# A change to a kernel

A Trainium2 kernel in raw Bass. Each change is traced through the code before it is run; then its result is given, and at the end why.

## The inputs

The reference program's inputs, by name, type and shape:

~~~text
x: float32 [4, 256, 128]
ctx_1024: float32 [4, 1601, 128]
mask_1x1xSxS2_if1: int32 [1, 1, 256, 1601]
g_xattn: float32 [1]
g_ffn: float32 [1]
L0_xattn_W_Q: float32 [128, 128]
L0_xattn_W_K: float32 [128, 128]
L0_xattn_W_V: float32 [128, 128]
L0_xattn_W_T: float32 [128, 128]
L0_ffn_w1: float32 [8, 512, 128]
L0_ffn_w2: float32 [8, 128, 256]
L0_ffn_router_w: float32 [8, 128]
~~~

## The kernel

This version passes the check below. Parts that the changes do not touch are left out, as marked.

~~~python
from contextlib import ExitStack
import numpy as np
import concourse.bass as bass
from concourse import mybir
FP32, BF16 = mybir.dt.float32, mybir.dt.bfloat16
I32, U32 = mybir.dt.int32, mybir.dt.uint32
ALU, ACT, AX = mybir.AluOpType, mybir.ActivationFunctionType, mybir.AxisListType
P = 128
B, S, D = 4, 256, 128
SK = 1601
H, DH = 16, 8
E, INTER = 8, 256
QH = 4
NQ = H // QH
QT = S // P
KT = -(-SK // P)
TAIL = SK - (KT - 1) * P
PARTS = 3
ROWS = PARTS * PARTS * DH
NEG = ROWS
KR = ROWS + PARTS
BANK = 512
CH = -(-SK // BANK)
CW = [min(BANK, SK - c * BANK) for c in range(CH)]
CHUNKS = QT * (QH * (CH - 1) + 1)
STEPS = (KT + 1) // 2
SLOTS = QH * (STEPS - 1) + QH // 2
QUADS = [(t, c) for t in range(QT) for c in range(CH - 1)] + [(t, CH - 1) for t in range(QT)]
QUAD_SET = [(i + 1) % 2 for i in range(len(QUADS))]
LEAD = 12
RING, SPARE_BANK = 5, 6
RAMP = 10
TILES = INTER // P
NT = E * TILES
CTX = 2
HW = DH + 1
HELD = 3
VW = 32
EPS = 1e-5
MASKED = -float(2 ** 100)
SCALE = 1.0 / float(np.sqrt(DH))
S_OCOPY, S_OTR, S_ONORM = 3, 8, 9
S_VALUES, S_NEGATE, S_MTR = 4, 15, 17
FIRST_LATER = 3
S_HT, S_HTCOPY, S_PROJ, S_X1, S_RSTD, S_XN, S_XNTR, S_XNCOPY, S_ROUTE, S_TOP = 11, 12, 14, (14, 15, 16), 17, 19, 21, 21, 23, (23, 24, 25)
S_EXPO = 1
LATE_UNIT = (B - 1) * NQ + NQ - 1
S_PICK_WEIGHT = (0, 1, 1, 2)
S_HOTS, S_RANK, S_POS, S_SCATTER = 0, 2, (3, 4), 5
S_SUMS = (4, 5, 6, 7, 8)
S_Y_PLACES = (4, 5, 6, 7, 8)
S_NEG_LOAD = 18
FIRST_LOADS = {13: "ww", 19: "rrr", 20: "w", 21: "rrr", 23: "w", 24: "rrr", 25: "rr"}
SPARSE = B - 1
PICKS = 2
COLS = PICKS * QT
MOST = SPARSE * S // P
NS = SPARSE * S * PICKS // P - 1 + E - 1 + 1
ROW_TILES = E * MOST + E - 1
ZERO_PIECES = 5
ZERO_AT = [(2, 13), (2, 19), (3, 13), (3, 19), (4, 8)]
ZERO_FILL = (2, 10)
WW = 2 * INTER + TILES * D
W_BUFS, ROW_BUFS, XT_BUFS, Y_BUFS = 4, 11, 2, 4
FIRST_SPARSE = (B - 1) * NQ + 1
CHAIN_UNIT = B * NQ
SPARSE_AT = [(FIRST_SPARSE, 23, 25, 26, 28, 6),
             (FIRST_SPARSE + 1, 0, 2, 3, 5, 6), (FIRST_SPARSE + 1, 4, 6, 7, 10, 6), (FIRST_SPARSE + 1, 7, 9, 10, 14, 6),
             (FIRST_SPARSE + 1, 12, 14, 15, 18, 6), (FIRST_SPARSE + 1, 16, 18, 19, 22, 6), (FIRST_SPARSE + 1, 20, 22, 23, 26, 6),
             (FIRST_SPARSE + 1, 24, 26, 27, 30, 6),
             (FIRST_SPARSE + 2, 2, 4, 5, 10, 3), (FIRST_SPARSE + 2, 5, 7, 8, 12, 4), (FIRST_SPARSE + 2, 8, 10, 11, 14, 6),
             (FIRST_SPARSE + 2, 10, 13, 14, 17, 3), (FIRST_SPARSE + 2, 13, 16, 17, 20, 4), (FIRST_SPARSE + 2, 16, 19, 20, 23, 6),
             (FIRST_SPARSE + 2, 19, 22, 23, 27, 3),
             (CHAIN_UNIT, 1, 3, 5, 12, 4), (CHAIN_UNIT, 3, 9, 10, 16, 3), (CHAIN_UNIT, 9, 15, 17, 19, 2), (CHAIN_UNIT, 15, 18, 20, 22, 3)]
LAST_SCATTERS = 1
LATE_SCORES = 3
def at_slot(u, s):
    return (u, s) if s < SLOTS else (u + 1, s - SLOTS)
TURN_AT, UP_AT, GATE_AT, DOWN_AT = ([at_slot(row[0], row[k]) for row in SPARSE_AT] for k in range(1, 5))
TILE_BANK = [row[5] for row in SPARSE_AT]
FIRST_CHAIN_DOWN = 9
WEIGH_AFTER = (9, 12, 15)
PIECE_SLOTS = (4, 7, 12, 14, 21)
PIECES = ([("Q", 0, 0), ("V", 1, 0), ("V", 1, 1), ("Q", 0, 1), ("V", 1, 2), ("V", 1, 3)] + [("K", 1, i) for i in range(CH)]
          + [(kind, b, i) for b, kinds in ((2, "VK"), (3, "KV")) for i in range(CH) for kind in kinds])
AHEAD, AHEAD_COMMON = 7, 2
assert NS == 19 and {len(a) for a in (TURN_AT, UP_AT, GATE_AT, DOWN_AT)} == {NS}
def hold(eng, sem, n):
    if n > 0:
        eng.wait_ge(sem, n)
class Chain:
    def __init__(self, eng, sem, start=0):
        self.eng, self.sem, self.n = eng, sem, start
    def link(self, ins):
        ins.then_inc(self.sem, 1)
        self.n = self.n + 1
        self.eng.wait_ge(self.sem, self.n)
def following(b, q, by=1):
    return (b + (q + by) // NQ, (q + by) % NQ)
def chunk_rows(n):
    t, r = divmod(n, QH * (CH - 1) + 1)
    if r < QH * (CH - 1):
        return t, [r % QH], r // QH
    return t, list(range(QH)), CH - 1
def chunk_at(g):
    return 1 + g // CHUNKS, g % CHUNKS
def chunks_in(n):
    first = n + min(LEAD, (n + 1) // 2)
    last = n + 1 + min(LEAD, (n + 2) // 2)
    return [g for g in range(first, last) if g < CHUNKS * (B * NQ - 1)]
def neg_slot(u, s):
    return s + (FIRST_LATER if u == 0 else 0)
def wide_ring(n):
    b, q = divmod(n // SLOTS, NQ)
    return 0 < b < B - 1 and q > 0
def ring_tables():
    banks, before = {}, {}
    latest = {i: ("quad", len(QUADS)) for i in range(RING)}
    latest[SPARE_BANK] = None
    oldest = [SPARE_BANK] + list(range(RING))
    for n in range(B * NQ * SLOTS):
        allowed = list(range(RING if n < SLOTS * LATE_UNIT else LATE_SCORES)) + ([SPARE_BANK] if wide_ring(n) else [])
        for kind, m in [("scores", n)] + [("chunk", g) for g in chunks_in(n)]:
            bank = [i for i in oldest if i in allowed][0]
            oldest.remove(bank)
            oldest.append(bank)
            banks[kind, m] = bank
            before[kind, m] = latest[bank]
            latest[bank] = (kind, m + 1)
    return banks, before
def piece_at(slot):
    u, s = divmod(slot, SLOTS)
    if s not in PIECE_SLOTS or u < 0:
        return None
    n = AHEAD + u * len(PIECE_SLOTS) + PIECE_SLOTS.index(s)
    return n if n < len(PIECES) else None
def row_piece(n):
    return sum(kind != "V" for kind, _, _ in PIECES[:n])
def piece_after(kind, b):
    return 1 + max(n for n, what in enumerate(PIECES) if what[0:2] == (kind, b))
def sparse_at(table, u, s):
    return [i for i, at in enumerate(table) if at == (u, s)]
def next_slot(at):
    return (at[0], at[1] + 1) if at[1] + 1 < SLOTS or at[0] == CHAIN_UNIT else (at[0] + 1, 0)
COPY_AT = [next_slot(at) for at in DOWN_AT]
STORE_AT = [next_slot(at) for at in COPY_AT]
def by_dve(at):
    return at[0] == LATE_UNIT
def copies(table, n):
    return sum(not by_dve(at) for at in table[:n]), sum(by_dve(at) for at in table[:n])
def wait_copies(eng, sems, table, n):
    for one, count in zip(sems, copies(table, n)):
        hold(eng, one, count)
def downs_before(u, s):
    return sum(at < (u, s) for at in DOWN_AT if at[0] < CHAIN_UNIT or at[1] < FIRST_CHAIN_DOWN)
def turned_aside(i):
    return TURN_AT[i][0] < LATE_UNIT
def turns_before(u, s):
    return sum(turned_aside(i) and at < (u, s) for i, at in enumerate(TURN_AT))
def visit(u):
    return 2 if NQ <= u <= FIRST_SPARSE else 4
def value_tiles(u, s):
    found = []
    for back in (1, 0):
        n = visit(u - back)
        at = [n // 2 * QH * (t // n + 1) + 1 for t in range(KT - 1)] + [SLOTS + 2]
        found = found + [(back, t) for t in range(KT) if at[t] == back * SLOTS + s]
    return found
def block_kernel(nc, x, ctxT, mask, g_x, g_f, W_Q, W_K, W_V, W_T, w12, rT, out):
    es = ExitStack()
    sb = lambda name, shape, dt: es.enter_context(nc.sbuf_tensor(name, shape, dt))
    ps = lambda name, dt=FP32: es.enter_context(nc.psum_tensor(name, [P, BANK * 4 // (2 if dt == BF16 else 4)], dt))
    sem = lambda name: es.enter_context(nc.semaphore(name))
    with es:
        k_parts_dram = nc.dram_tensor("k_parts", [B, H, PARTS, DH, SK], BF16).ap()
        slot_x = nc.dram_tensor("slot_x", [ROW_TILES * P, D], FP32).ap()
        slot_y = nc.dram_tensor("slot_y", [NS * P, D], FP32).ap()
        q_parts_dram = nc.dram_tensor("q_parts", [H, PARTS, PARTS, DH, B * S], BF16).ap()
        wq, wk, wv, wt = (sb(n, [P, D], FP32) for n in ("wq", "wk", "wv", "wt"))
        w2 = sb("w2", [P, E, TILES, D], FP32)
        wr = sb("wr", [P, E], FP32)
        gates = sb("gates", [P, 2], FP32)
        gate_t = sb("gate_t", [P, 2], FP32)
        ctx_in = sb("ctx_in", [P, CTX, SK], FP32)
        masked_q = sb("masked_q", [P, QT, SK], BF16)
        ones_row = sb("ones_row", [PARTS, SK], BF16)
        most_masked = sb("most_masked", [1, 1], FP32)
        any_masked = sb("any_masked", [1, 1], I32)
        ident = sb("ident", [P, P], FP32)
        ident_b = sb("ident_b", [P, P], BF16)
        ident_neg = sb("ident_neg", [P, P], BF16)
        ones_col = sb("ones_col", [P, 1], BF16)
        iota_i = sb("iota_i", [P, E], I32)
        iota_f = sb("iota_f", [P, E], FP32)
        minus_half = sb("minus_half", [P, B * QT], FP32)
        stats = sb("stats", [P, B * QT, 6], FP32)
        meanvar = sb("meanvar", [P, B * QT, 2], FP32)
        rstd = sb("rstd", [P, B * QT], FP32)
        split0 = sb("split0", [P, PARTS, SK], BF16)
        q_split = sb("q_split", [P, PARTS, B * S], BF16)
        new_rows = sb("new_rows", [P, 2, BANK], FP32)
        wq_unit = sb("wq_unit", [P, D], FP32)
        key_words = [sb(f"keys{i}", [P, QH * SK // 2], FP32) for i in range(NQ)]
        keys = [words[:, :].bitcast(BF16).rearrange("p (j k) -> p j k", k=SK) for words in key_words]
        queries = [sb(f"queries{i}", [P, QH, S], BF16) for i in range(NQ)]
        values = sb("values", [P, B, KT, D], FP32)
        value_t = [sb(f"value_t{i}", [P, KT, QH, HW], FP32) for i in range(2)]
        probs = sb("probs", [P, HELD * QH, 2 * S], FP32)
        probs_tail = sb("probs_tail", [P, QH // 2, 2 * S], FP32)
        chunk_max = sb("chunk_max", [P, 2, QT, QH, CH], FP32)
# ... lines 211 to 290 left out
        banks = es.enter_context(nc.psum_tensor("banks", [P, 8 * BANK], FP32))
        bank = [banks[:, i * BANK:(i + 1) * BANK] for i in range(8)]
# ... lines 293 to 297 left out
        slot_bank = lambda i: bank[TILE_BANK[i]]
        turn_bank = lambda i: down_bank if turned_aside(i) else slot_bank(i)
        y_bank = lambda i: down_bank if DOWN_AT[i] < (CHAIN_UNIT, FIRST_CHAIN_DOWN) else fill_down[i % len(fill_down)]
        key_banks, value_banks, ahead_banks = bank[0:4], [bank[4], bank[5], bank[5], bank[6]], bank[0:4]
        xnT_banks, q_unit_bank, q_rows_bank, count_bank = [bank[7], bank[1]], bank[2], bank[3], bank[4]
# ... lines 303 to 330 left out
        out_copied, out_T, out_step, heads_ready = sem("out_copied"), sem("out_T"), sem("out_step"), sem("heads_ready")
# ... lines 332 to 342 left out
        rank_ready, place_step, rank_used, place_ready = sem("rank_ready"), sem("place_step"), sem("rank_used"), sem("place_ready")
        scattered, table_step, table_ready = sem("scattered"), sem("table_step"), sem("table_ready")
        shift_step, y_place_ready, short_ready = sem("shift_step"), sem("y_place_ready"), sem("short_ready")
        pick_step, picks_ready = sem("pick_step"), sem("picks_ready")
        ld_slot_w = [sem(f"ld_slot_w{i}") for i in range(W_BUFS)]
        ld_rows = [sem(f"ld_rows{i}") for i in range(ROW_BUFS)]
        rows_turned, y_ready = sem("rows_turned"), sem("y_ready")
# ... lines 350 to 355 left out
        def _(sp):
            x_rows = x.rearrange("b (t p) d -> p (b t) d", p=P)
            out_rows = out.rearrange("b (t p) d -> b p t d", p=P)
            def load_keys(b, q):
                for c in range(PARTS):
                    rows = slice(c * PARTS * DH, (c + 1) * PARTS * DH)
                    sp.dma_start(keys[q][rows, :, :],
                                 k_parts_dram[b, q::NQ].rearrange("j p d k -> (p d) j k")).then_inc(ld_unit[q], 16)
            def load_queries(b, q):
                sp.dma_start(queries[q][0:ROWS, :, :],
                             q_parts_dram[q::NQ, :, :, :, b * S:(b + 1) * S].rearrange("j c p d t -> (c p d) j t")
                             ).then_inc(ld_unit[q], 16)
            def load_unit(b, q):
                load_keys(b, q)
                load_queries(b, q)
            def load_neg(u):
                sp.wait_ge(neg_rows_ready, u + 1)
                for p in range(PARTS):
                    sp.dma_start(queries[u % NQ][NEG + p:NEG + p + 1, :, :],
                                 neg_rows[p * QH:(p + 1) * QH, :]).then_inc(neg_in, 16)
            def store_keys(b):
                sp.wait_ge(row_cut, 2 + CH * b)
                for p in range(PARTS):
                    sp.dma_start(k_parts_dram[b, :, p], splits[b % 2][:, p, :]).then_inc(k_stored[b % 2], 16)
            half = 2 * BANK
            sp.dma_start(xs[:, :, :], x_rows).then_inc(ld_x, 16)
            sp.dma_start(wk[:, :], W_K).then_inc(ld_wk, 16)
            sp.dma_start(ctx_in[:, 0, 0:half], ctxT[0, :, 0:half]).then_inc(ld_ctx[0], 16)
            sp.dma_start(ctx_in[:, 0, half:SK], ctxT[0, :, half:SK]).then_inc(ld_ctx_end, 16)
            sp.dma_start(wq[:, :], W_Q).then_inc(ld_wq, 16)
            sp.dma_start(wv[:, :], W_V).then_inc(ld_wv, 16)
            for t in range(QT):
                sp.dma_start(mask_in[:, t, 0:SK], mask.rearrange("(t p) k -> p t k", p=P)[:, t, :]).then_inc(ld_mask[t], 16)
            sp.dma_start(gates[:, 0:1], g_x.rearrange("(o g) -> o g", o=1).broadcast_to([P, 1])).then_inc(ld_gates, 16)
            sp.dma_start(gates[:, 1:2], g_f.rearrange("(o g) -> o g", o=1).broadcast_to([P, 1])).then_inc(ld_gates, 16)
            sp.wait_ge(rows_ready, 1)
            for i in range(NQ):
                sp.dma_start(keys[i][NEG:KR, :, :], ones_row[:, None, :].broadcast_to([PARTS, QH, SK])
                             ).then_inc(ones_rows, 16)
            sp.dma_start(ctx_in[:, 1, :], ctxT[1]).then_inc(ld_ctx[1], 16)
            for p, made in enumerate((k_hi, k_mid, k_lo)):
                sp.wait_ge(made, CH)
                sp.dma_start(k_parts_dram[0, :, p], split0[:, p, :]).then_inc(k_stored[0], 16)
            sp.wait_ge(k_stored[0], 16 * PARTS)
            load_keys(0, 0)
            sp.wait_ge(q_stored, 16 * PARTS * PARTS)
            load_queries(0, 0)
            load_unit(0, 1)
            sp.wait_ge(neg_rows_ready, 1)
            for p in range(1, PARTS):
                sp.dma_start(queries[0][NEG + p:NEG + p + 1, :, :], neg_rows[p * QH:(p + 1) * QH, :]).then_inc(neg_in, 16)
            sp.wait_ge(neg_in, 16 * PARTS)
            sp.wait_ge(v_ready, CH)
            sp.dma_start(ctx_in[:, 0, :], ctxT[2]).then_inc(ld_ctx[2], 16)
            load_unit(0, 2)
            sp.wait_ge(row_cut, 2)
            for c in range(PARTS):
                for p in range(PARTS):
                    sp.dma_start(q_parts_dram[:, c, p, :, S:B * S], q_split[:, c, S:B * S]).then_inc(q_rest_stored, 16)
            def begin(u):
                if u == 1:
                    load_unit(0, 3)
                    store_keys(1)
                    sp.wait_ge(piece_ready, piece_after("K", 1))
                    sp.dma_start(ctx_in[:, 1, :], ctxT[3]).then_inc(ld_ctx[3], 16)
                if u >= 2 and u + 2 < B * NQ:
                    b, q = divmod(u + 2, NQ)
                    sp.wait_ge(scores_ready, SLOTS * (u - 1))
                    if q == 0:
                        sp.wait_ge(k_stored[b % 2], 16 * PARTS * (1 + b // 2))
                    if u == 2:
                        sp.wait_ge(q_rest_stored, 16 * PARTS * PARTS)
                    load_unit(b, q)
                if u == 3:
                    store_keys(2)
                    store_keys(3)
                if u == 2:
                    sp.wait_ge(mask_used, QT)
                    sp.dma_start(w1[:, :, :], w12[:, :, 0:2 * INTER].rearrange("e p i -> p e i")).then_inc(ld_fw, 16)
                    sp.dma_start(w2[:, :, :, :], w12[:, :, 2 * INTER:WW].rearrange("e p (t h) -> p e t h", h=D)).then_inc(ld_fw, 16)
                    sp.dma_start(wt[:, :], W_T).then_inc(ld_fw, 16)
                    sp.dma_start(wr[:, :], rT).then_inc(ld_fw, 16)
            def load_slot_weights(i):
                expert = sp.value_load(expert_i[0:1, i:i + 1], min_val=0, max_val=E - 1)
                sp.dma_start(w_slots[:, i % W_BUFS, :], w12[bass.ds(expert, 1), :, :].rearrange("e p w -> p (e w)")
                             ).then_inc(ld_slot_w[i % W_BUFS], 16)
            def load_rows(i):
                row = sp.value_load(row_i[0:1, i:i + 1], min_val=0, max_val=(ROW_TILES - 1) * P)
                sp.dma_start(rows_in[:, i % ROW_BUFS, :], slot_x[bass.ds(row, P), :]).then_inc(ld_rows[i % ROW_BUFS], 16)
            def store_y(i):
                wait_copies(sp, y_copied, COPY_AT, i + 1)
                sp.dma_start(slot_y[i * P:(i + 1) * P, :], y_rows[:, i % Y_BUFS, :]).then_inc(y_stored[i % Y_BUFS], 16)
            def sparse_slot(u, s):
                if u == FIRST_SPARSE and s in FIRST_LOADS:
                    if s == min(FIRST_LOADS):
                        sp.wait_ge(scores_ready, SLOTS * FIRST_SPARSE)
                        sp.wait_ge(table_ready, 2)
                    done = "".join(what for at, what in FIRST_LOADS.items() if at < s)
                    for n, what in enumerate(FIRST_LOADS[s]):
                        i = done.count(what) + FIRST_LOADS[s][:n].count(what)
                        if what == "w":
                            load_slot_weights(i)
                            continue
                        if i == 0:
                            sp.wait_ge(scattered, 16 * SPARSE * COLS)
                        load_rows(i)
                for i in sparse_at(UP_AT, u, s):
                    if i + ROW_BUFS < NS:
                        sp.wait_ge(rows_turned, i + 1)
                        load_rows(i + ROW_BUFS)
                for i in sparse_at(COPY_AT, u, s):
                    if i + W_BUFS < NS:
                        sp.wait_ge(y_ready, i + 1)
                        load_slot_weights(i + W_BUFS)
                for i in sparse_at(STORE_AT, u, s):
                    store_y(i)
            def units(b, tail, attn, last):
                for q in range(NQ):
                    u = NQ * b + q
                    if q == 0 and tail:
                        hold(sp, var_ready, b - 1)
                        if b == 1:
                            sp.wait_ge(k_stored[1], 16 * PARTS * 2)
                        sp.dma_start(x_b[:, :, :], x[b - 1].rearrange("(t p) d -> p t d", p=P)).then_inc(x_b_in, 16)
                    if attn:
                        begin(u)
                    for s in range(SLOTS):
                        if (u, s) in ZERO_AT:
                            n = ZERO_AT.index((u, s))
                            sp.wait_ge(zeros_ready, 1)
                            sp.dma_start(slot_x.rearrange("(p r) d -> p (r d)", p=P).rearrange("p (n k) -> p n k", n=ZERO_PIECES)[:, n, :],
                                         zeros).then_inc(zeros_stored, 16)
                        if u <= CHAIN_UNIT:
                            sparse_slot(u, s)
                        if s == S_NEG_LOAD and attn and not (last and q == NQ - 1):
                            load_neg(u + 1)
            units(0, False, True, False)
            units(1, True, True, False)
            for b in range(2, B - 1):
                units(b, True, True, False)
            units(B - 1, True, True, True)
            units(B, True, False, True)
            for b in range(B):
                if b < SPARSE:
                    sp.wait_ge(merged, b + 1)
                else:
                    sp.wait_ge(down_used, E)
                sp.dma_start(out_rows[b], x1s[:, b, :, :]).then_inc(out_stored, 16)
            sp.wait_ge(out_stored, 16 * B)
        @block.gpsimd
        def _(pool):
            nc.gpsimd.memset(minus_half[:, :], -0.5).then_inc(const_ready, 1)
            nc.gpsimd.memset(ident[:, :], 0.0).then_inc(zeroed, 1)
            nc.gpsimd.memset(ident_b[:, :], 0.0).then_inc(zeroed, 1)
            nc.gpsimd.memset(ident_neg[:, :], 0.0).then_inc(zeroed, 1)
            pool.wait_ge(zeroed, 3)
            for m, fill in ((ident, 1.0), (ident_b, 1.0), (ident_neg, MASKED)):
                nc.gpsimd.affine_select(out=m[:, :], in_=m[:, :], compare_op=ALU.not_equal, fill=fill, base=0,
                                        pattern=[[-1, P]], channel_multiplier=1).then_inc(ident_ready, 1)
            def load_values(b, q):
                i = q % 2
                nc.gpsimd.tensor_copy(value_t[i][:, 0:KT - 1, :, 0:DH],
                                      values[:, b, 0:KT - 1, :].rearrange("p t (j r d) -> p t j r d", r=NQ, d=DH)[:, :, :, q, :]
                                      ).then_inc(values_ready, 1)
                nc.gpsimd.tensor_copy(value_t[i][0:TAIL, KT - 1, :, 0:DH],
                                      values[0:TAIL, b, KT - 1, :].rearrange("p (j r d) -> p j r d", r=NQ, d=DH)[:, :, q, :]
                                      ).then_inc(values_ready, 1)
            nc.gpsimd.memset(wq_unit[:, :], 0.0).then_inc(wq_zeroed, 1)
            nc.gpsimd.memset(ones_col[:, :], 1.0).then_inc(const_ready, 1)
            nc.gpsimd.iota(iota_i[:, :], pattern=[[1, E]], base=0, channel_multiplier=0).then_inc(const_ready, 1)
# ... lines 526 to 532 left out
            nc.gpsimd.tensor_tensor(rstd[:, :], rstd[:, :], minus_half[:, :], ALU.pow).then_inc(rstd_ready, 1)
            def split(rows, part, sem, at):
                steps = Chain(pool, sem, at)
                steps.link(nc.gpsimd.tensor_copy(part[0], rows))
                steps.link(nc.gpsimd.tensor_tensor(rows, rows, part[0], ALU.subtract))
                steps.link(nc.gpsimd.tensor_copy(part[1], rows))
                return nc.gpsimd.tensor_tensor(part[2], rows, part[1], ALU.subtract)
            def split_rows(n):
                kind, b, c = PIECES[n]
                m = row_piece(n)
                pool.wait_ge(piece_out, n + 1)
                if kind == "K":
                    parts, cols, w = splits[b % 2], slice(c * BANK, c * BANK + CW[c]), CW[c]
                    if c == 0:
                        hold(pool, k_stored[b % 2], 16 * PARTS * (b // 2))
                else:
                    parts, cols = q_split, slice(S + c * BANK, min(S + (c + 1) * BANK, B * S))
                    w = cols.stop - cols.start
                split(new_rows[:, m % 2, 0:w], [parts[:, p, cols] for p in range(PARTS)], cut_step, 3 * m).then_inc(row_cut, 1)
# ... lines 552 to 562 left out
            def negate(b, q):
                u = NQ * b + q
                pool.wait_ge(max_ready, u + 1)
                hold(pool, neg_T, u)
                steps = Chain(pool, neg_step, 4 * u)
                part = [neg_parts[:, :, p, :] for p in range(PARTS)]
                steps.link(nc.gpsimd.tensor_scalar(neg_max[:, :, :], row_max[:, :, :], -1.0, None, ALU.mult))
                steps.link(nc.gpsimd.tensor_copy(part[0], neg_max[:, :, :]))
                steps.link(nc.gpsimd.tensor_tensor(neg_rest[:, :, :], neg_max[:, :, :], part[0], ALU.subtract))
                steps.link(nc.gpsimd.tensor_copy(part[1], neg_rest[:, :, :]))
                nc.gpsimd.tensor_tensor(part[2], neg_rest[:, :, :], part[1], ALU.subtract).then_inc(neg_parts_ready, 1)
            def sparse_constants():
                steps = Chain(pool, sparse_const_step)
                nc.gpsimd.memset(ones_sq[:, :], 1.0)
                nc.gpsimd.memset(prior[:, :, :], 0.0)
                steps.link(nc.gpsimd.memset(below[:, :], 1.0))
                steps.link(nc.gpsimd.memset(upto[:, :, :], 0.0))
                for e in range(E):
                    nc.gpsimd.memset(upto[:, e, 0:e + 1], 1.0)
                nc.gpsimd.iota(tile_i[:, :], pattern=[[1, NS]], base=0, channel_multiplier=0)
                nc.gpsimd.affine_select(out=below[:, :], in_=below[:, :], compare_op=ALU.is_gt, fill=0.0, base=0,
                                        pattern=[[1, P]], channel_multiplier=-1).then_inc(sparse_consts, 1)
            def add_prior(b):
                if b == SPARSE:
                    return
                pool.wait_ge(hots_ready, b)
                steps = Chain(pool, prior_step, (COLS - 1) * (b - 1))
                src = prior[:, b - 1, :]
                for c in range(COLS):
                    ins = nc.gpsimd.tensor_tensor(prior[:, b, :], src, hots[:, b - 1, c, :], ALU.add)
                    if c < COLS - 1:
                        steps.link(ins)
                    src = prior[:, b, :]
                ins.then_inc(prior_ready, 1)
            def scatter(b, cols):
                pool.wait_ge(place_ready, b)
                pool.wait_ge(zeros_stored, 16 * ZERO_PIECES)
                for c in cols:
                    i = COLS * (b - 1) + c
                    nc.gpsimd.indirect_dma_start(slot_x[:, :], bass.IndirectOffsetOnAxis(ap=place_i[:, i:i + 1], axis=0),
                                                 xn2[:, c % QT, :], None).then_inc(scattered, 16)
            def table():
                pool.wait_ge(table_step, 2)
# ... lines 606 to 618 left out
            def pick():
                pool.wait_ge(y_place_ready, 1)
                for i in range(Y_BUFS):
                    pool.wait_ge(y_stored[i], 16 * len(range(i, NS, Y_BUFS)))
                for b in range(SPARSE):
                    for c in range(COLS):
                        i = COLS * b + c
                        nc.gpsimd.indirect_dma_start(y_picked[:, i, :], None, slot_y[:, :],
                                                     bass.IndirectOffsetOnAxis(ap=y_place[:, i:i + 1], axis=0)
                                                     ).then_inc(picked[b], 16)
            def merge(b):
                steps = Chain(pool, merge_step, b)
                x1 = x1s[:, b, :, :]
                for k in range(PICKS):
                    pool.wait_ge(weighed, PICKS * b + k + 1)
                    i = COLS * b + k * QT
                    last = nc.gpsimd.tensor_tensor(x1, x1, y_picked[:, i:i + QT, :], ALU.add)
                    if k < PICKS - 1:
                        steps.link(last)
                last.then_inc(merged, 1)
# ... lines 639 to 645 left out
            def units(b, tail, attn, last):
                for q in range(NQ):
                    u = NQ * b + q
                    more = attn and not (last and q == NQ - 1)
                    for s in range(SLOTS):
# ... lines 651 to 666 left out
                        if tail and q == 1 and b <= SPARSE and s == S_SCATTER:
                            scatter(b, range(COLS - LAST_SCATTERS if b == SPARSE else COLS))
                            add_prior(b)
                        if (u, s) == ZERO_FILL:
# ... lines 671 to 687 left out
        def _(act):
# ... lines 689 to 693 left out
            def v_copy(b, g, src):
                w, tiles = (P, slice(4 * g, 4 * g + 4)) if g < CH - 1 else (TAIL, slice(KT - 1, KT))
                return nc.scalar.copy(values[0:w, b, tiles, :], src[0:w, 0:(tiles.stop - tiles.start) * D].rearrange(
                    "p (t n) -> p t n", n=D))
            def first_values(g):
                act.wait_ge(v_ready, g + 1)
                v_copy(0, g, value_banks[g]).then_inc(v_copied, 1)
            def second_part(c):
                cols = slice(c * BANK, c * BANK + CW[c])
                act.wait_ge(k_rest, c + 1)
                nc.scalar.copy(split0[:, 1, cols], key_rest[:, cols]).then_inc(k_mid, 1)
# ... lines 705 to 715 left out
            def piece_copy(n, src):
                kind, b, c = PIECES[n]
                act.wait_ge(piece_ready, n + 1)
                if kind == "V":
                    v_copy(b, c, src).then_inc(piece_out, 1)
                    return
                m = row_piece(n)
                hold(act, row_cut, m - 1)
                w = CW[c] if kind == "K" else min(BANK, (B - 1) * S - c * BANK)
                nc.scalar.copy(new_rows[:, m % 2, 0:w], src[:, 0:w]).then_inc(piece_out, 1)
            def exponentials(b, q, s):
                n = NQ * SLOTS * b + SLOTS * q + s
                act.wait_ge(scores_ready, n + 1)
                if s % QH == 0:
# ... lines 730 to 732 left out
                    elif t < HELD:
                        hold(act, pv_done, KT * (u - 1) + 2 * (STEPS - 1 - HELD + t + 1))
                    else:
                        act.wait_ge(pv_done, KT * u + 2 * (t - HELD + 1))
                if s < QH * (STEPS - 1):
                    nc.scalar.activation(probs[:, s % (HELD * QH), :], ring[ring_bank["scores", n]][:, :], ACT.Exp,
                                         scale=SCALE).then_inc(probs_ready, 1)
                else:
                    nc.scalar.activation(probs_tail[0:TAIL, s % QH, :], ring[ring_bank["scores", n]][0:TAIL, :], ACT.Exp,
                                         scale=SCALE).then_inc(probs_ready, 1)
            def neg_copy(b, q):
                act.wait_ge(neg_T, NQ * b + q + 1)
                hold(act, neg_in, 16 * PARTS * (NQ * b + q))
                nc.scalar.copy(neg_rows[:, :], down_b[0:PARTS * QH, 0:S]).then_inc(neg_rows_ready, 1)
# ... lines 747 to 755 left out
            def tanh_tile(g, bank):
                act.wait_ge(up_ready, g + 1)
                hold(act, inner_ready, g - 1)
                nc.scalar.activation(th[:, g % 2, :], bank[:, 0:S], ACT.Tanh, scale=0.5).then_inc(th_ready, 1)
            def weigh(b):
                act.wait_ge(picks_ready, 1)
                act.wait_ge(picked[b], 16 * COLS)
                for k in range(PICKS):
                    for t in range(QT):
                        y = y_picked[:, COLS * b + k * QT + t, :]
                        last = nc.scalar.activation(y, y, ACT.Copy, scale=pick_w[:, b, t, k:k + 1])
                    last.then_inc(weighed, 1)
            def rows_copy(i):
                act.wait_ge(rows_turned, i + 1)
                hold(act, up_ready, i + 1 - XT_BUFS)
                nc.scalar.copy(rows_T[:, i % XT_BUFS, :], turn_bank(i)[:, 0:P]).then_inc(rows_T_ready[0], 1)
            def y_copy(i):
                act.wait_ge(y_ready, i + 1)
                hold(act, y_stored[i % Y_BUFS], 16 * (i // Y_BUFS))
                nc.scalar.copy(y_rows[:, i % Y_BUFS, :], y_bank(i)[:, 0:D]).then_inc(y_copied[0], 1)
            def units(b, tail, attn, last):
                for q in range(NQ):
                    u = NQ * b + q
                    for s in range(SLOTS):
# ... lines 780 to 798 left out
                        if tail and q == 1 and s == S_EXPO:
                            act.wait_ge(rel_ready, b)
                            nc.scalar.activation(expo[:, b - 1, :, :], rel[:, b - 1, :, :], ACT.Exp).then_inc(expo_ready, 1)
                        for i in sparse_at(COPY_AT, u, s):
                            if not by_dve((u, s)):
                                y_copy(i)
# ... lines 805 to 820 left out
        def _(dve):
# ... lines 822 to 824 left out
            for i in range(B * QT):
                dve.wait_ge(ln_step, B * QT + i if i else B * QT)
                nc.vector.bn_aggr(meanvar[:, i, :], stats[:, i, :]).then_inc(ln_step, 1)
            dve.wait_ge(wq_zeroed, 1)
# ... lines 829 to 835 left out
            def masks(t):
                dve.wait_ge(ld_mask[t], 16)
                nc.vector.tensor_scalar(masked_q[:, t, :], mask_in[:, t, 0:SK], 0, None, ALU.is_equal).then_inc(mask_used, 1)
            def xnT_copy(g):
                dve.wait_ge(xnT_ready, g + 1)
                nc.vector.tensor_copy(xnT[:, g * BANK:(g + 1) * BANK], xnT_banks[g][:, :]).then_inc(xnT_copied, 1)
# ... lines 842 to 847 left out
            def row_maxima(u):
                hold(dve, neg_parts_ready, u)
                nc.vector.reduce_max(row_max[:, :, :], chunk_max[:, u % 2, :, :, :], axis=AX.X).then_inc(max_ready, 1)
# ... lines 851 to 860 left out
            def chunk(g):
# ... lines 862 to 865 left out
                if len(heads_in) == 1:
                    dst, src = chunk_max[:, u % 2, t, heads_in[0], c:c + 1], src[:, 0:CW[c]]
                else:
                    dst, src = chunk_max[:, u % 2, t, :, c], src[:, 0:QH * CW[c]].rearrange("p (j k) -> p j k", k=CW[c])
                nc.vector.reduce_max(dst, src, axis=AX.X).then_inc(chunk_used, 1)
# ... lines 871 to 877 left out
            def normalise(u, q):
                dve.wait_ge(out_T, u + 1)
                steps = Chain(dve, out_step, u)
                src = down_bank[:, 0:S].rearrange("p (t j c) -> p t j c", t=QT, j=QH)
                steps.link(nc.vector.reciprocal(denom[:, :, :], src[:, :, :, DH]))
                if q == 0:
                    hold(dve, hT_ready, u // NQ)
                dst = heads[:, :, :].rearrange("p t (j r d) -> p t j r d", r=NQ, d=DH)[:, :, :, q, :]
                nc.vector.tensor_tensor(dst, src[:, :, :, 0:DH], denom[:, :, :, None].broadcast_to([P, QT, QH, DH]),
                                        ALU.mult).then_inc(heads_ready, 1)
# ... lines 888 to 905 left out
            def norm2(b):
                dve.wait_ge(rstd2_ready, b)
                hold(dve, scattered, 16 * COLS * min(b - 1, SPARSE))
                x1 = x1s[:, b - 1, :, :]
                for t in range(QT):
                    last = nc.vector.tensor_scalar(xn2[:, t, :], x1[:, t, :], meanvar2[:, t, 0:1], rstd2[:, t:t + 1],
                                                   ALU.subtract, ALU.mult)
                last.then_inc(xn2_ready, 1)
# ... lines 914 to 932 left out
            def find_hots(b):
                iota = iota_f[:, None, :].broadcast_to([P, QT, E])
                for k in range(PICKS):
                    last = nc.vector.tensor_tensor(hots[:, b - 1, k * QT:(k + 1) * QT, :], iota,
                                                   top_f[:, :, k:k + 1].broadcast_to([P, QT, E]), ALU.is_equal)
                last.then_inc(hots_ready, 1)
# ... lines 939 to 951 left out
            def rows_copy(i):
                dve.wait_ge(rows_turned, i + 1)
                hold(dve, up_ready, i + 1 - XT_BUFS)
                nc.vector.tensor_copy(rows_T[:, i % XT_BUFS, :], slot_bank(i)[:, 0:P]).then_inc(rows_T_ready[1], 1)
            def y_copy(i):
                dve.wait_ge(y_ready, i + 1)
                hold(dve, y_stored[i % Y_BUFS], 16 * (i // Y_BUFS))
                nc.vector.tensor_copy(y_rows[:, i % Y_BUFS, :], y_bank(i)[:, 0:D]).then_inc(y_copied[1], 1)
# ... lines 960 to 975 left out
            def table_sums(step):
                if step == 2:
                    dve.wait_ge(table_step, 4)
                    nc.vector.tensor_tensor(passed[:, :, :], ends[0:1, None, :].broadcast_to([1, NS, E]),
                                            tile_f[:, :, None].broadcast_to([1, NS, E]), ALU.is_le).then_inc(table_step, 1)
                    return
                target, src, after = ((tiles_of[:, :], full[:, :, :], 1), (ends[:, :], ends_in[:, :, :], 3), None,
                                      (expert_f[:, :], passed[:, :, :], 5), (row_f[:, :], passed_short[:, :, :], 6))[step]
                dve.wait_ge(table_step, after)
                if step == 4:
                    dve.wait_ge(short_ready, 2)
                nc.vector.reduce_sum(target, src, axis=AX.X).then_inc(table_step, 1)
# ... lines 988 to 1021 left out
            def gate_tile(g, bank):
                dve.wait_ge(th_ready, g + 1)
                hold(dve, inner_ready, g - 1)
                gated = (gated0, gated1)[g % 2]
                steps = Chain(dve, gated_step, g)
                steps.link(nc.vector.scalar_tensor_tensor(gated[:, :], th[:, g % 2, :], 1.0, bank[:, 0:S],
                                                          ALU.add, ALU.mult))
                before = g - 4
                hold(dve, y_ready, min(before + 1, NS))
                hold(dve, down_ready, (before - NS) // TILES + 1 if before >= NS else 0)
                nc.vector.tensor_tensor(inner[:, g % 4, :], gated[:, :], bank[:, S:2 * S], ALU.mult).then_inc(inner_ready, 1)
            def add_expert(e, bank):
                dve.wait_ge(down_ready, e + 1)
                hold(dve, down_used, e)
                x1 = x1s[:, B - 1, :, :]
                for t in range(QT):
                    last = nc.vector.scalar_tensor_tensor(x1[:, t, :], bank[:, t * D:(t + 1) * D],
                                                          combine[:, t, e:e + 1], x1[:, t, :], ALU.mult, ALU.add)
                last.then_inc(down_used, 1)
            def units(b, tail, attn, last):
                for q in range(NQ):
                    u = NQ * b + q
                    for s in range(SLOTS):
# ... lines 1045 to 1058 left out
                        if tail and attn and q == 1:
# ... lines 1060 to 1063 left out
                            if b == SPARSE and s in S_SUMS:
                                table_sums(S_SUMS.index(s))
                        if u == LATE_UNIT and s in S_Y_PLACES:
                            y_places(S_Y_PLACES.index(s))
                        for step, at in enumerate(S_PICK_WEIGHT):
                            if (u, s) == (LATE_UNIT, at):
                                pick_weights(step)
                        for i in sparse_at(COPY_AT, u, s):
                            if by_dve((u, s)):
                                y_copy(i)
# ... lines 1074 to 1098 left out
        def _(pe):
            def project_values(b, g, dst):
                for t in range(4 * g, min(4 * g + 4, KT)):
                    w = P if t < KT - 1 else TAIL
                    v = nc.tensor.matmul(dst[0:w, (t % 4) * D:(t % 4 + 1) * D],
                                         ctx_in[:, b % CTX, t * P:t * P + w], wv[:, :], start=True, stop=True)
                return v
            def project_keys(b, c, dst):
                return nc.tensor.matmul(dst[:, 0:CW[c]], wk[:, :], ctx_in[:, b % CTX, c * BANK:c * BANK + CW[c]],
                                        start=True, stop=True)
            def project(n, dst):
                kind, b, i = PIECES[n]
                if b:
                    pe.wait_ge(ld_ctx[b], 16)
                if kind == "Q":
                    cols = slice(S + i * BANK, min(S + (i + 1) * BANK, B * S))
                    return nc.tensor.matmul(dst[:, 0:cols.stop - cols.start], wq[:, :], xnT[:, cols], start=True, stop=True)
                return project_keys(b, i, dst) if kind == "K" else project_values(b, i, dst)
            def quad(i):
                t, c = QUADS[i]
# ... lines 1119 to 1129 left out
            def neg_transpose(b, q):
                u = NQ * b + q
                pe.wait_ge(neg_parts_ready, u + 1)
                for t in range(QT):
                    last = nc.tensor.transpose(down_b[0:PARTS * QH, t * P:(t + 1) * P],
                                               neg_parts[:, t, :, :].rearrange("p c j -> p (c j)"), ident_b[:, :])
                last.then_inc(neg_T, 1)
            def transpose_x(g):
                for i in range(4 * g, 4 * g + 4):
                    pe.wait_ge(xn_ready, i + 1)
                    last = nc.tensor.transpose(xnT_banks[g][:, (i % 4) * P:(i % 4 + 1) * P], xn[:, i, :], ident[:, :])
                last.then_inc(xnT_ready, 1)
# ... lines 1142 to 1184 left out
            def attention(with_mask):
                def ring_free(kind, n):
                    if ring_before[kind, n] is None:
                        return
                    earlier, count = ring_before[kind, n]
                    pe.wait_ge({"scores": probs_ready, "chunk": chunk_used, "quad": quad_used}[earlier], count)
# ... lines 1191 to 1205 left out
                def scores(b, q, s):
# ... lines 1207 to 1211 left out
                    for i in range(2):
                        j, t = (s % QH, 2 * (s // QH) + i) if s < QH * (STEPS - 1) else (2 * (s % QH) + i, KT - 1)
                        w = P if t < KT - 1 else TAIL
                        dst = slot_bank[0:w, i * S:(i + 1) * S]
                        last = nc.tensor.matmul(dst, keys[q][0:KR, j, t * P:t * P + w], queries[q][0:KR, j, :],
# ... lines 1217 to 1222 left out
                def piece(n):
                    hold(pe, piece_out, n)
                    project(n, up_bank).then_inc(piece_ready, 1)
                def probs_v(u, q, kt):
                    pe.wait_ge(probs_ready, SLOTS * u + min(QH * (kt // 2 + 1), SLOTS))
                    if kt == 0:
                        pe.wait_ge(values_ready, 2 * (u + 1))
                        hold(pe, out_copied, u)
                    w = P if kt < KT - 1 else TAIL
                    for j in range(QH):
                        if kt < KT - 1:
                            p = probs[:, QH * (kt // 2 % HELD) + j, (kt % 2) * S:(kt % 2 + 1) * S]
                        else:
                            p = probs_tail[0:w, j // 2, (j % 2) * S:(j % 2 + 1) * S]
                        last = nc.tensor.matmul(pv_bank[32 * j:32 * j + HW, 0:S], value_t[q % 2][0:w, kt, j, :], p,
                                                start=kt == 0, stop=kt == KT - 1)
                    last.then_inc(pv_done, 1)
                def down_bank_free(b, tail, q, s, attn, last):
                    u = NQ * b + q
                    hold(pe, heads_ready, (u if s > S_OTR else u - 1) if attn or q == 0 else NQ * b)
                    if attn:
                        pe.wait_ge(neg_rows_ready, u + 2 if s > neg_slot(u, S_MTR) and not (last and q == NQ - 1) else u + 1)
                    if tail:
                        hold(pe, rank_used, min(SPARSE, b if q > 1 or q == 1 and s > S_RANK else b - 1))
                        wait_copies(pe, y_copied, COPY_AT, downs_before(u, s))
                        wait_copies(pe, rows_T_ready, TURN_AT, turns_before(u, s))
                        if q == 0 and s > S_ROUTE or q > 0:
# ... lines 1250 to 1252 left out
                def rank(b):
                    pe.wait_ge(sparse_consts, 1)
                    hold(pe, prior_ready, b - 1)
                    pe.wait_ge(hots_ready, b)
                    spread = lambda src, n: src[:, None, :].broadcast_to([P, n, E])
                    dst = lambda c, n: down_bank[:, c * E:(c + n) * E].rearrange("p (c e) -> p c e", e=E)
                    nc.tensor.matmul(dst(0, COLS + 1), ones_sq[:, :], spread(prior[:, b - 1, :], COLS + 1), start=True, stop=False)
                    for c in range(COLS):
                        nc.tensor.matmul(dst(c + 1, COLS - c), ones_sq[:, :], spread(hots[:, b - 1, c, :], COLS - c),
                                         start=False, stop=False)
                    nc.tensor.matmul(dst(0, COLS), below[:, :], hots[:, b - 1, :, :], start=False, stop=True).then_inc(rank_ready, 1)
                def slot_bank_free(i):
                    used = [n for n in range(i) if TILE_BANK[n] == TILE_BANK[i]]
                    if used:
                        pe.wait_ge(inner_ready, used[-1] + 1)
                    elif TILE_BANK[i] < RING:
                        pe.wait_ge(probs_ready, SLOTS * TURN_AT[i][0])
                        pe.wait_ge(chunk_used, CHUNKS * (B * NQ - 1))
                def turn_rows(i):
                    pe.wait_ge(ld_rows[i % ROW_BUFS], 16 * (i // ROW_BUFS + 1))
                    if not turned_aside(i):
                        slot_bank_free(i)
                    nc.tensor.transpose(turn_bank(i)[:, 0:P], rows_in[:, i % ROW_BUFS, :], ident[:, :]).then_inc(rows_turned, 1)
                def slot_up(i):
                    if turned_aside(i):
                        slot_bank_free(i)
                    wait_copies(pe, rows_T_ready, TURN_AT, i + 1)
                    pe.wait_ge(ld_slot_w[i % W_BUFS], 16 * (i // W_BUFS + 1))
                    for m in range(4):
                        last = nc.tensor.matmul(slot_bank(i)[:, m * P:(m + 1) * P], w_slots[:, i % W_BUFS, m * P:(m + 1) * P],
                                                rows_T[:, i % XT_BUFS, :], start=True, stop=True)
                    last.then_inc(up_ready, 1)
                def slot_down(i):
                    pe.wait_ge(inner_ready, i + 1)
                    if y_bank(i) is not down_bank:
                        wait_copies(pe, y_copied, COPY_AT, i + 1 - len(fill_down))
                    for m in range(TILES):
                        last = nc.tensor.matmul(y_bank(i)[:, 0:D], inner[:, i % 4, m * P:(m + 1) * P],
                                                w_slots[:, i % W_BUFS, 2 * INTER + m * D:2 * INTER + (m + 1) * D],
                                                start=m == 0, stop=m == TILES - 1)
                    last.then_inc(y_ready, 1)
                def expert_up(n, banks):
                    e, i = n // TILES, n % TILES
                    hold(pe, inner_ready, NS + max(0, n + 1 - len(banks)))
                    if n == 0:
                        pe.wait_ge(xn2T_copied, B)
                    for k in range(2):
                        last = nc.tensor.matmul(banks[n % len(banks)][:, k * S:(k + 1) * S], w1[:, e, k * INTER + i * P:k * INTER + (i + 1) * P],
                                                xn2Ts[B % 2][:, :], start=True, stop=True)
                    last.then_inc(up_ready, 1)
                def expert_down(e, bank):
                    pe.wait_ge(inner_ready, NS + TILES * (e + 1))
                    for t in range(QT):
                        for i in range(TILES):
                            last = nc.tensor.matmul(bank[:, t * D:(t + 1) * D],
                                                    inner[:, (NS + TILES * e + i) % 4, t * P:(t + 1) * P], w2[:, e, i, :],
                                                    start=i == 0, stop=i == TILES - 1)
                    last.then_inc(down_ready, 1)
# ... lines 1311 to 1339 left out
                def units(b, tail, attn, last):
                    for q in range(NQ):
                        u = NQ * b + q
                        for s in range(SLOTS):
# ... lines 1344 to 1350 left out
                            for back, kt in value_tiles(u, s):
                                if before if back else attn:
                                    probs_v(u - back, (q - back) % NQ, kt)
                            if s == S_OTR and before:
# ... lines 1355 to 1367 left out
                            if s == S_RANK and q == 1 and tail and b <= SPARSE:
                                down_bank_free(b, tail, q, s, attn, last)
                                rank(b)
                            for i in sparse_at(DOWN_AT, u, s):
                                if y_bank(i) is down_bank:
                                    down_bank_free(b, tail, q, s, attn, last)
# ... lines 1374 to 1394 left out
                def last_down(e):
                    hold(pe, down_used, e + 1 - len(down_banks))
                    if e == 0:
                        pe.wait_ge(rel_ready, B)
                    if e == 1:
                        wait_copies(pe, y_copied, COPY_AT, NS)
                    expert_down(e, down_banks[e % len(down_banks)])
                for n in range(NT):
# ... lines 1403 to 1410 left out
def kernel(**inputs):
# ... lines 1412 to 1432 left out
    args = [nc.dram_tensor(k, v.shape, mybir.dt.from_np(v.dtype), kind="ExternalInput").ap() for k, v in arrays.items()]
    out = nc.dram_tensor("out", (B, S, D), FP32, kind="ExternalOutput").ap()
# ... lines 1435 to 1438 left out
~~~

## The check

Each version is built for the chip and then run in the instruction-level simulator with its race detector on. The run must end, and the outputs must be finite and agree with the reference within bounds. A version can fail by a data race, a semaphore race, a deadlock, NaN or inf, wrong values, a read of memory that it has not written, or a refusal by the build. The simulator fills memory that was never written with NaN and refuses most reads of bytes that still belong to an earlier tile.

## Change 1, to the kernel above

~~~diff
--- before.py
+++ after.py
@@ -64,9 +64,9 @@
 W_BUFS, ROW_BUFS, XT_BUFS, Y_BUFS = 4, 11, 2, 4
 FIRST_SPARSE = (B - 1) * NQ + 1
 CHAIN_UNIT = B * NQ
-SPARSE_AT = [(FIRST_SPARSE, 23, 25, 26, 28, 6),
-             (FIRST_SPARSE + 1, 0, 2, 3, 5, 6), (FIRST_SPARSE + 1, 4, 6, 7, 10, 6), (FIRST_SPARSE + 1, 7, 9, 10, 14, 6),
-             (FIRST_SPARSE + 1, 12, 14, 15, 18, 6), (FIRST_SPARSE + 1, 16, 18, 19, 22, 6), (FIRST_SPARSE + 1, 20, 22, 23, 26, 6),
+SPARSE_AT = [(FIRST_SPARSE, 24, 26, 27, 30, 6),
+             (FIRST_SPARSE + 1, 2, 4, 5, 8, 6), (FIRST_SPARSE + 1, 6, 8, 9, 11, 6), (FIRST_SPARSE + 1, 9, 11, 12, 15, 6),
+             (FIRST_SPARSE + 1, 13, 15, 16, 19, 6), (FIRST_SPARSE + 1, 17, 19, 20, 22, 6), (FIRST_SPARSE + 1, 20, 22, 23, 26, 6),
              (FIRST_SPARSE + 1, 24, 26, 27, 30, 6),
              (FIRST_SPARSE + 2, 2, 4, 5, 10, 3), (FIRST_SPARSE + 2, 5, 7, 8, 12, 4), (FIRST_SPARSE + 2, 8, 10, 11, 14, 6),
              (FIRST_SPARSE + 2, 10, 13, 14, 17, 3), (FIRST_SPARSE + 2, 13, 16, 17, 20, 4), (FIRST_SPARSE + 2, 16, 19, 20, 23, 6),
@@ -142,7 +142,7 @@
     return [i for i, at in enumerate(table) if at == (u, s)]
 def next_slot(at):
     return (at[0], at[1] + 1) if at[1] + 1 < SLOTS or at[0] == CHAIN_UNIT else (at[0] + 1, 0)
-COPY_AT = [next_slot(at) for at in DOWN_AT]
+COPY_AT = [at if at[0] < LATE_UNIT else next_slot(at) for at in DOWN_AT]
 STORE_AT = [next_slot(at) for at in COPY_AT]
 def by_dve(at):
     return at[0] == LATE_UNIT
@@ -441,6 +441,8 @@
                              ).then_inc(ld_slot_w[i % W_BUFS], 16)
             def load_rows(i):
                 row = sp.value_load(row_i[0:1, i:i + 1], min_val=0, max_val=(ROW_TILES - 1) * P)
+                if i == 0:
+                    sp.wait_ge(scattered, 16 * SPARSE * COLS)
                 sp.dma_start(rows_in[:, i % ROW_BUFS, :], slot_x[bass.ds(row, P), :]).then_inc(ld_rows[i % ROW_BUFS], 16)
             def store_y(i):
                 wait_copies(sp, y_copied, COPY_AT, i + 1)
@@ -456,8 +458,6 @@
                         if what == "w":
                             load_slot_weights(i)
                             continue
-                        if i == 0:
-                            sp.wait_ge(scattered, 16 * SPARSE * COLS)
                         load_rows(i)
                 for i in sparse_at(UP_AT, u, s):
                     if i + ROW_BUFS < NS:
~~~

### Trace

1. The diff, hunk by hunk.
 - `SPARSE_AT` rows 0 to 6: new turn/up/gate/down slots, with the bank still 6. This moves writes to `down_bank` (turns, y) and `bank[6]`, the `rows_T`, `inner` and `y_rows` copies, and SP's loads.
 - `COPY_AT`: downs before `LATE_UNIT` are copied in the down's own slot; `STORE_AT` follows.
 - `load_rows`: takes the `scattered` wait, after the `value_load`.
 - `sparse_slot`: loses that wait.

2. Constants. KT = 13, STEPS = 7, SLOTS = 4·6+2 = 26. FIRST_SPARSE = 13, LATE_UNIT = 15, CHAIN_UNIT = 16. With `at_slot`:
 - turns 0..7: (13,24), then unit 14 slots 2, 6, 9, 13, 17, 20, 24;
 - ups: (14,0), 4, 8, 11, 15, 19, 22, (15,0);
 - downs: (14,4), 8, 11, 15, 19, 22, (15,0), (15,4).
 The old unit-14 turns were 0, 4, 7, 12, 16, 20, 24, and the old downs 2, 5, 10, 14, 18, 22.

3. `scattered` wait: `load_rows(0)` is called once, from `FIRST_LOADS[19]`. The `value_load` now precedes the wait, but it reads `row_i`, which is guarded by `table_ready` 2 at slot 13. The DMA from `slot_x` still follows the wait for 16·3·4 = 192. Later row loads come after it on SP. This is closed by the wait inside `load_rows`.

4. Same-slot copies: does ACT in (14,4) wait for something that PE can give only after ACT's later work? `y_copy(0)` needs `y_ready` 1. `slot_down(0)` needs `inner_ready` 1, from the gate at (14,1), and `down_bank_free` wants `y_copied` for `downs_before(14,4)` = 0 and the turns at (13,24) and (14,2), copied before. No printed cycle appears. Down 6 at (15,0) keeps its copy at (15,1) on DVE, so the engine split is unchanged.

5. `bank[6]` reuse: `slot_up(1)` at (14,4) waits `inner_ready` 1, gate 0 at (14,1). `slot_up(4)` at (14,15) waits 4, gate 3 at (14,12). `slot_up(7)` at (15,0) waits 7, gate 6 at (14,23). All are earlier slots and guarded.

6. Other users of `down_bank`. `normalise` reads `down_bank[:, 0:S]` after `out_T`, scheduled by `S_ONORM` = 9; the transpose is issued at `S_OTR` = 8. `neg_transpose` writes `down_b` and goes with `S_MTR` = 17. `rank` is at slot 2 only for q == 1, so the turn at (14,2), q = 2, does not meet it. New visits at slots 8 and 17 do meet the other two; the old unit-14 visits hit neither.

7. Is down 1 at (14,8) ordered after `normalise`? In PE's loop `if s == S_OTR and before:` is printed before `for i in sparse_at(DOWN_AT, u, s):`, so the output transpose of unit 13 is issued first and `slot_down(1)` follows. `down_bank_free` waits `heads_ready` for `u if s > S_OTR else u - 1`. With s = 8, the comparison 8 > 8 is false, so it waits 13. `normalise(13)` is the one that makes it 14, after waiting `out_T` 14.

8. Can another wait supply that order?
 - `neg_rows_ready` 15 comes from ACT, for the negatives used by unit 14.
 - `rank_used` concerns rank.
 - `y_copied` for `downs_before(14,8)` = 1 and `rows_T_ready` for 3 turns are ACT copies.
 - `slot_down(1)` adds `inner_ready` 2, from DVE's gate at (14,5), which precedes `normalise` at slot 9 in DVE's stream.
 None follows `normalise(13)`. The y matmul writes `down_bank[:, 0:128]`, while DVE reads columns 0..255 of the same bank. The Trainium skill says that a TensorE write and a VectorE read on the same bank and quadrant must be guarded by a semaphore, since engines run independently. The write does not wait for that read.

9. Turn 5 at (14,17): the same form of hazard. `neg_slot(14,17)` is 17, so `s > neg_slot` is false and the wait is only 15, not 16. If the turn comes after the neg transpose, `neg_copy` is not awaited; `turns_before` uses strict `<`, so in the other order the turn of the same slot is not counted. The relative order is in left-out lines, so this stays secondary.

10. Other downs: 11 and 15 exceed 8 and wait 14; 19 and 22 exceed 17 and wait both. Slot 4 precedes the transpose. These are sound on the printed waits.

11. Weighing: the row-load move and the early copies hold. The first fault expected is the PE write of y 1, which does not wait for DVE's read of the transposed attention output in `down_bank`, present whatever the timing; wrong heads would be its consequence. The race detector should report it first.

Verdict before the run: it fails with a data race (chance of passing: 5 in 100).

### Result

The version failed with a data race.

~~~text
PsumBankConflict: PSUM bank conflict (core 0): DVE READ(banks) and the earlier Activation READ(banks) both use PSUM bank 7, partitions 0-31, and nothing orders them: the earlier instruction is Activation instruction #472 and engine DVE is only synchronized with Activation instructions through #470.
Prior Instruction I-2512 : ACT TensorCopy wait:S[y_ready]>=2 out=[dt.float32@ctx_in_set+2816:[[3202, 128], [1, 128]]] in=[dt.float32@banks_set+3584:[[4096, 128], [1, 128]]]  update:S[y_copied_by_act]++1
Current Instruction I-3876 : DVE Reciprocal wait:S[out_T]>=14 out=[dt.float32@denom_set:[[8, 128], [1, 8]]] in=[dt.float32@banks_set+3592:[[4096, 128], [32, 8]]]  update:S[out_step]++1
~~~

## Trying a fix

Steps 7 and 8 found down 1's missing wait for `normalise(13)`, not the reported pair: Activation #472 is `y_copy(1)` (`y_ready` 2), the current DVE reciprocal is `normalise(13)` (`out_T` 14), both on bank 7. Down 1 needs slot 7, turn 2 slot 5 for spacing; step 9's turn 5 moves to slot 16.

~~~diff
--- before.py
+++ after.py
@@ -66,6 +66,6 @@
 CHAIN_UNIT = B * NQ
 SPARSE_AT = [(FIRST_SPARSE, 24, 26, 27, 30, 6),
-             (FIRST_SPARSE + 1, 2, 4, 5, 8, 6), (FIRST_SPARSE + 1, 6, 8, 9, 11, 6), (FIRST_SPARSE + 1, 9, 11, 12, 15, 6),
-             (FIRST_SPARSE + 1, 13, 15, 16, 19, 6), (FIRST_SPARSE + 1, 17, 19, 20, 22, 6), (FIRST_SPARSE + 1, 20, 22, 23, 26, 6),
+             (FIRST_SPARSE + 1, 2, 4, 5, 7, 6), (FIRST_SPARSE + 1, 5, 8, 9, 11, 6), (FIRST_SPARSE + 1, 9, 11, 12, 15, 6),
+             (FIRST_SPARSE + 1, 13, 15, 16, 19, 6), (FIRST_SPARSE + 1, 16, 19, 20, 22, 6), (FIRST_SPARSE + 1, 20, 22, 23, 26, 6),
              (FIRST_SPARSE + 1, 24, 26, 27, 30, 6),
              (FIRST_SPARSE + 2, 2, 4, 5, 10, 3), (FIRST_SPARSE + 2, 5, 7, 8, 12, 4), (FIRST_SPARSE + 2, 8, 10, 11, 14, 6),
~~~

At slot 8 `downs_before` becomes 2, so the output transpose likely waits for both y copies through `down_bank_free`; at slot 17 `turns_before` counts turn 5 before the negative transpose. No turn and down share a slot, and each down keeps two slots from the preceding turn. The risk is a same-slot `y_copy` placed in ACT's left-out order before work PE needs, which would deadlock. Buffer counts stay unchanged, so a pass is likely. Chance of passing: 80 in 100.

The patched version passed the check.

The run confirms that the patched version passes; it was not run on a chip. The patch cures the fault and keeps the same-slot copies and the moved wait, giving up slots 8, 6 and 17. Slot 7 is a choice, not what down 1 "needs". Turn 2's spacing guesses at left-out lines, and neither turn move was tested alone. "No turn and down share a slot" is false at (15,10) and (16,1), though turns 11 and 15 write banks 3 and 4. "Each down keeps two slots from the preceding turn" holds in unit 14, but is false at (15,14), (15,17), (15,20) and (16,16), each one slot after a turn; the change and the patch leave those rows alone.

## Why change 1 failed

The deciding rule is the Trainium skill's PSUM page: two engines in one bank and quadrant need ordering, reads against reads included.

Before the change, down 1 stood at (14,5) and its copy at (14,6). Then `downs_before(14, 8)` was 2, so the transpose likely waited for the copy, and `out_T` passed that order to DVE. The transpose's own call of `down_bank_free` is in left-out lines, and the patch rests on the same call.

A chip could be harmed: where the two reads overlap in time, that page reports error 1004 and mostly wrong data.

The trace in hindsight. Step 7 decided it, with step 8: the failing `s > S_OTR` comparison leaves down 1, and so its copy, with no wait for `normalise(13)`. The result confirms that missing order for ACT's copy against DVE, not for the PE write of step 8.

Step 8 is false in "DVE reads columns 0..255": the view spans those, but the reads take columns 0 to 8 of each 32, ending at 232.

Step 1 is false in "rows 0 to 6": row 6, (20, 22, 23, 26), stands on a changed line but is unchanged, so only rows 0 to 5 moved. Step 11 is false in "The race detector should report it first": the detector reported the two reads, ACT's and DVE's, and not the PE write.

Step 9's doubt about the turn at (14,17) rested on left-out lines and was never run alone. The patched version does not have it: its unit-14 turns are 2, 5, 9, 13, 16, 20, 24, and its downs 4, 7, 11, 15, 19, 22.

To carry over. When scheduled work on a shared PSUM bank moves to another slot, test each new slot for equality with the bank's other users' slots: strict `<` and `>` wait formulas leave out the same-slot case. Include the engine that evacuates the result, since two reads of one bank also collide.
